# A change to a kernel

A Trainium2 kernel in raw Bass. Each change is traced through the code before it is run; then its result is given, and at the end why.

## The inputs

From the reference program:

~~~python
kernel_name = 'mk_flamingo_gated_d2_seqx_r4_8abd23'
~~~

The reference program's inputs, by name, type and shape:

~~~text
x: float32 [4, 1024, 256]
ctx_1024: float32 [4, 77, 256]
mask_BxS2_bk0: bool [4, 77]
g_xattn: float32 [2]
g_ffn: float32 [2]
L0_xattn_Wq: float32 [256, 256]
L0_xattn_bq: float32 [256]
L0_xattn_Wk: float32 [256, 256]
L0_xattn_bk: float32 [256]
L0_xattn_Wv: float32 [256, 256]
L0_xattn_bv: float32 [256]
L0_xattn_Wo: float32 [256, 256]
L0_xattn_bo: float32 [256]
L0_ffn_router_weight: float32 [8, 256]
L0_ffn_gate_up_proj: float32 [8, 256, 256]
L0_ffn_down_proj: float32 [8, 256, 128]
L0_ffn_shared_gate_w: float32 [512, 256]
L0_ffn_shared_up_w: float32 [512, 256]
L0_ffn_shared_down_w: float32 [256, 512]
L0_ffn_shared_expert_gate_w: float32 [1, 256]
L1_xattn_W_Q: float32 [256, 1024]
L1_xattn_W_K: float32 [256, 1024]
L1_xattn_W_V: float32 [256, 1024]
L1_xattn_W_O: float32 [1024, 256]
L1_ffn_gate_w: float32 [32, 256]
L1_ffn_w_gate_up: float32 [32, 256, 256]
L1_ffn_w_down: float32 [32, 128, 256]
L1_ffn_shared_w_gate_up: float32 [256, 256]
L1_ffn_shared_w_down: float32 [128, 256]
~~~

## The kernel

This version passes the check below. Parts that the changes do not touch are left out, as marked.

~~~python
from contextlib import ExitStack
import numpy as np
import concourse.bass as bass
from concourse import mybir
ALU = mybir.AluOpType
ACT = mybir.ActivationFunctionType
AX = mybir.AxisListType
F32 = mybir.dt.float32
BF16 = mybir.dt.bfloat16
I32 = mybir.dt.int32
F32R = mybir.dt.float32r
P = 128
B, L, D = 4, 1024, 256
S = 77
T = B * L
TILES = T // P
CHUNK = 512
CT = CHUNK // P
CHUNKS = T // CHUNK
KD = D // P
# ... lines 21 to 25 left out
K0 = 2
# ... lines 27 to 31 left out
HS = H1 * S
EPS = 1e-5
E1, K1, CAP = 32, 4, 256
SLOTS = E1 * CAP
ROW = 292
# ... lines 37 to 42 left out
def want(eng, sem, value):
    if isinstance(value, int) and value <= 0:
        return
    eng.wait_ge(sem, value)
# ... lines 47 to 55 left out
        self.eng, self.sem, self.base, self.i, self.local = eng, sem, 0, None, 0
# ... lines 57 to 63 left out
    def mark(self, ins):
        ins.then_inc(self.sem, 1)
        if self.i is None:
            self.base += 1
            return self.base
        self.local += 1
        return self.per * self.i + (self.base + self.local)
    def need(self, count):
        wait_apart(self.eng, self.sem, count, self.passed)
    def __call__(self, ins):
        self.need(self.mark(ins))
def build(nc, io):
    root = ExitStack()
    with root:
        def sem(name):
            return root.enter_context(nc.semaphore(name))
        def sb(name, shape, dt=F32, at=root):
            return at.enter_context(nc.sbuf_tensor(name, shape, dt))
        bank = root.enter_context(nc.psum_tensor("bank", [P, 8, 512], F32))
        x = sb("x_res", [P, TILES, D])
        ident = sb("ident", [P, P])
        gates = sb("gates", [P, 4])
        tg = sb("tanh_gates", [P, 4])
# ... lines 87 to 96 left out
        mv = sb("mv", [P, 2, CT, 2], at=early)
        veps = sb("veps", [P, 2, CT], at=early)
        rstd = sb("rstd", [P, 2, CT], at=early)
# ... lines 100 to 115 left out
        slots_d = nc.dram_tensor("slots_d", (CAP + SLOTS, ROW), F32, kind="Internal").ap()
        slots0_d = nc.dram_tensor("slots0_d", (PAD0 + 2 * P, ROW0), F32, kind="Internal").ap()
        y0_d = nc.dram_tensor("y0_d", (T * K0, D), F32, kind="Internal").ap()
        acc_d = nc.dram_tensor("acc_d", (T + 2 * P, D), F32, kind="Internal").ap()
        out = io["out"]
        x_v = io["x"].rearrange("(n p) d -> p n d", p=P)
        out_stored = sem("out_stored")
# ... lines 123 to 189 left out
        with one:
# ... lines 191 to 245 left out
            FOLD = ((6, 7), (2, 3))
# ... lines 247 to 579 left out
        with two:
# ... lines 581 to 701 left out
            with nc.Block() as block:
# ... lines 703 to 931 left out
                def _(dve):
# ... lines 933 to 982 left out
                    def weigh(c):
# ... lines 984 to 998 left out
                        rows = rows_of(c)
# ... lines 1000 to 1142 left out
                def _(pe):
                    def product3(to, a_hi, a_lo, b_hi, b_lo, start, stop):
                        pe.matmul(to, a_hi, b_hi, start=start, stop=False)
                        pe.matmul(to, a_hi, b_lo, start=False, stop=False)
                        return pe.matmul(to, a_lo, b_hi, start=False, stop=stop)
# ... lines 1148 to 1151 left out
                    def logits(c):
                        pe.wait_ge(ln_xT, 2 * (c + QB) + 2)
                        for t in range(CT):
                            for k in range(KD):
                                tok = slice(t * P, (t + 1) * P)
# ... lines 1157 to 1159 left out
                    def ranks(c):
                        pe.wait_ge(rank_ready, RANK + c + 1)
                        tiles = slice(c * CT, (c + 1) * CT)
                        to = bank[:, 1, 0:CT * E0]
# ... lines 1164 to 1169 left out
                    def gate_up(c, u):
                        g = SU * c + u
                        for half, free, done, to in ((0, sg_ready, gate_mm, 4), (1, prod_ready, up_mm, 6)):
                            want(pe, free, g - 1)
                            cols = slice((2 * (E0 + u) + half) * P, (2 * (E0 + u) + half + 1) * P)
# ... lines 1175 to 1178 left out
                    def down(c, u):
# ... lines 1180 to 1185 left out
                        cols = slice((E0 + u) * D, (E0 + u + 1) * D)
                        for t in range(CT):
                            tok = slice(t * P, (t + 1) * P)
# ... lines 1189 to 1232 left out
                    def block_gate_up(s):
# ... lines 1234 to 1238 left out
                        for b in range(2):
                            tok = slice(b * P, (b + 1) * P)
# ... lines 1241 to 1250 left out
                    def block_down(s):
# ... lines 1252 to 1255 left out
                        for b in range(2):
                            tok = slice(b * P, (b + 1) * P)
# ... lines 1258 to 1275 left out
        early.close()
        late = root.enter_context(ExitStack())
# ... lines 1278 to 1285 stand in the diff
            JL = HS - (JC - 1) * P
            SPLIT = [(0, 6), (6, 6), (12, 4)]
            HP = SPLIT[2][0]
            wqk_hi = sb("wqk_hi", [P, 2, KD, HS], F32R, at=three)
# ... lines 1290 to 1304 stand in the diff
                             veps=sb(f"veps_{s}", [P, 2, 1], at=three), rstd=sb(f"rstd_{s}", [P, 2, 1], at=three),
                             summed=sem(f"{s}_summed"), stats=sem(f"{s}_stats"), eps=sem(f"{s}_eps"),
                             ready=sem(f"{s}_rstd_ready"))
# ... lines 1308 to 1315 stand in the diff
            mx = sb("mx", [P, 2, H1], at=three)
            den = sb("den", [P, 2, 2, H1], at=three)
            lg1 = sb("lg1", [P, 2, E1], at=three)
# ... lines 1319 to 1323 left out
            cum = sb("cum", [P, 2, E1], BF16, at=three)
            ws1 = sb("ws1", [P, 2, 2], at=three)
            wn = sb("wn", [P, 2, E1], at=three)
# ... lines 1327 to 1336 stand in the diff
            c3, c3_zero = sem("consts3"), sem("consts3_zero")
            a_xn, a_T, a_xT = sem("a_xn"), sem("a_T"), sem("a_xT")
            e_mm, mx_ready, exp_done, att_ready = sem("e_mm"), sem("mx_ready"), sem("exp_done"), sem("att_ready")
            at_T, at_out, av_mm, av_added = sem("at_T"), sem("at_out"), sem("av_mm"), sem("av_added")
# ... lines 1341 to 1350 stand in the diff
            chunk_base = [0, 0, 0] + [moved_to[i] + 32 * len(range(i, BLOCKS, NY0)) for i in range(4)] + [32]
            first_base = [16 * (CHUNKS // 2), 16 * (CHUNKS // 2), 16, 96]
# ... lines 1353 to 1356 left out
            def tile(n):
                return x[:, n, :]
            with nc.Block() as block:
                @block.sync
                def _(sp):
                    y0_v = y0_d.rearrange("(n p k) d -> p n k d", p=P, k=K0)
                    def first_rows(n):
                        sp.dma_start(y0[:, n, :, :], y0_v[:, n, :, :]).then_inc(first_in[n], 16)
                    def load_scores(b):
                        for w, src in ((wqk_hi, wqk_hi_d), (wqk_lo, wqk_lo_d)):
                            sp.dma_start(w[:, b % 2, :, :].bitcast(F32), src[b].rearrange("(k p) n -> p k n", p=P)).then_inc(wqk_in, 16)
                    def load_values(b):
                        for w, src in ((vwo_hi, vwo_hi_d), (vwo_lo, vwo_lo_d)):
                            sp.dma_start(w[:, b % 2, 0:(JC - 1) * D].bitcast(F32).rearrange("p (j n) -> p j n", n=D),
                                         src[b, 0:(JC - 1) * P, :].rearrange("(j p) n -> p j n", p=P)).then_inc(vwo_in, 16)
                            sp.dma_start(w[0:JL, b % 2, (JC - 1) * D:].bitcast(F32), src[b, (JC - 1) * P:HS, :]).then_inc(vwo_in, 16)
# ... lines 1373 to 1375 left out
                    sp.dma_start(wr1[:], io["wr1"].rearrange("(k p) n -> p k n", p=P)).then_inc(w3_in, 16)
                    sp.dma_start(sgu[:], io["sgu1"].rearrange("(k p) n -> p k n", p=P)).then_inc(w3_in, 16)
                    sp.dma_start(sdn[:], io["sd1"]).then_inc(w3_in, 16)
# ... lines 1379 to 1381 left out
                    for n in range(TILES):
# ... lines 1383 to 1389 left out
                        if n == TILES - NB:
                            for e in range(NB):
# ... lines 1392 to 1398 stand in the diff
                def _(pool):
                    def add_experts(c, k):
                        if k:
                            pool.wait_ge(chunk_in[c], chunk_base[c] + 16)
                        elif c == CHUNKS - 1:
                            pool.wait_ge(ln["a"]["summed"], CT + 1)
                        pool.dma_start(x[:, c * CT:(c + 1) * CT, :],
                                       y0_d.rearrange("(n p k) d -> p n k d", p=P, k=K0)[:, c * CT:(c + 1) * CT, k, :],
                                       accum_op=ALU.add).then_inc(chunk_in[c], 16)
                    def rstd(s, n, par):
                        r = ln[s]
                        pool.wait_ge(r["stats"], n + 1)
                        pool.tensor_scalar_add(r["veps"][:, par, :], r["mv"][:, par, 1:2], EPS).then_inc(r["eps"], 1)
                        pool.wait_ge(r["eps"], n + 1)
                        pool.tensor_tensor(r["rstd"][:, par, :], r["veps"][:, par, :], neghalf[:, 0:1], ALU.pow)\
                            .then_inc(r["ready"], 1)
                    def first():
# ... lines 1416 to 1421 left out
                        pool.iota(outrow[:], pattern=[[P, TILES]], base=0, channel_multiplier=1).then_inc(c3, 1)
# ... lines 1423 to 1429 left out
                    def step(n, par, scores, values, routes, dispatch):
# ... lines 1431 to 1438 left out
                        if routes:
                            rstd("b", n - 2, par)
                        if dispatch:
# ... lines 1442 to 1453 stand in the diff
                        act.wait_ge(a_T, n + 1)
                        want(act, e_mm, 3 * (n - 1))
                        act.activation(xa_hi[:, par, :], bank[:, 6, D:2 * D], ACT.Copy).then_inc(a_hi, 1)
                    def first():
                        evict_a(0, 0)
                    def evict_att(n, g):
                        act.wait_ge(at_T, 3 * n + (g + 1))
                        want(act, av_mm, n)
# ... lines 1462 to 1469 stand in the diff
                        if a == 0:
                            want(act, last_ready, n - 1)
                        for i in range(count):
                            h = h0 + i
                            last = act.activation(att[:, par, h * S:(h + 1) * S], bank[:, a, i * S:(i + 1) * S], ACT.Exp,
# ... lines 1475 to 1505 stand in the diff
                    def experts_added(n):
                        if n < CT:
                            dve.wait_ge(first_in[n], first_base[n] + 16)
# ... lines 1509 to 1513 left out
                    def sums(s, n, par):
                        dve.bn_stats(ln[s]["bst"][:, par, :], tile(n)).then_inc(ln[s]["summed"], 1)
                    def stats(s, n, par):
                        dve.wait_ge(ln[s]["summed"], n + 1)
                        dve.bn_aggr(ln[s]["mv"][:, par, :], ln[s]["bst"][:, par, :]).then_inc(ln[s]["stats"], 1)
                    def norm_a(n, par):
                        dve.wait_ge(ln["a"]["ready"], n + 1)
                        want(dve, a_T, n - 1)
                        dve.tensor_scalar(xa[:, par, 0:D - 1], x[:, n, 0:D - 1], ln["a"]["mv"][:, par, 0:1],
                                          ln["a"]["rstd"][:, par, :], ALU.subtract, ALU.mult).then_inc(a_xn, 1)
                    def largest(n, par, a):
                        h, count = SPLIT[a]
                        dve.wait_ge(e_mm, 3 * n + a + 1)
                        want(dve, exp_done, 3 * n - 5 + a)
                        e = bank[:, a, 0:count * S].rearrange("p (h s) -> p h s", s=S)
                        dve.tensor_reduce(mx[:, par, h:h + count], e, AX.X, ALU.min).then_inc(mx_ready, 1)
                    def low_a(n, par):
                        dve.wait_ge(a_hi, n + 1)
                        want(dve, e_mm, 3 * (n - 1))
                        dve.tensor_tensor(xa_lo[:, par, :], bank[:, 6, D:2 * D], xa_hi[:, par, :].bitcast(F32), ALU.subtract)\
                           .then_inc(a_xT, 1)
                    def low_att(n, g):
                        dve.wait_ge(at_hi, 3 * n + (g + 1))
                        want(dve, av_mm, n)
# ... lines 1538 to 1544 stand in the diff
                        dve.wait_ge(exp_done, 3 * n + groups)
                        return chain.mark(dve.reciprocal(den[:, par, 1, h0:h1], den[:, par, 0, h0:h1]))
                    def scale_heads(par, h0, h1):
                        heads = att[:, par, h0 * S:h1 * S].rearrange("p (h s) -> p h s", s=S)
# ... lines 1549 to 1559 stand in the diff
                        sums("a", 0, 0)
                        stats("a", 0, 0)
# ... lines 1562 to 1568 left out
                    def step(n, par, scores, values, routes, dispatch):
                        m, mp, r = n - 3, 1 - par, n - 2
                        ahead = scores and n + 1 < TILES
                        later = scores and n + 2 < TILES
                        added = 2 <= n < TILES + 2
                        if added:
                            dve.wait_ge(av_mm, n - 1)
                            dve.tensor_tensor(tile(n - 2), tile(n - 2), bank[:, 5, 0:D], ALU.add).then_inc(av_added, 1)
# ... lines 1577 to 1580 left out
                        if added:
                            dve.wait_ge(av_added, n - 1)
                            sums("b", n - 2, par)
                        if dispatch:
                            chain.need(picked)
                            dve.scalar_tensor_tensor(slot[:, mp, :], far[:, mp, :], FAR, pos, ALU.mult, ALU.add)\
                               .then_inc(pos_read, 1)
                        if added:
                            stats("b", n - 2, par)
                        if dispatch:
                            dve.wait_ge(pos_read, m + 1)
# ... lines 1592 to 1596 left out
                        if dispatch:
                            chain.need(picked)
                            picked = chain.mark(dve.max(slot8[:, mp, :], slot[:, mp, :]))
                        if routes:
# ... lines 1601 to 1649 stand in the diff
                            dve.wait_ge(ew_ready, r + 1)
                            weight = chain.mark(dve.scalar_tensor_tensor(wn[:, par, :], mselb[:, par, :], 1.0, ew[:, par, :],
                                                                         ALU.mult, ALU.mult, accum_out=ws1[:, par, 0:1]))
                        if scores:
                            inv = inverse(n, par, 0, HP, 2)
                        if routes:
                            chain.need(weight)
                            weight = chain.mark(dve.reciprocal(ws1[:, par, 1:2], ws1[:, par, 0:1]))
                        if scores:
                            chain.need(inv)
# ... lines 1660 to 1672 stand in the diff
                        pe.matmul(to, a_hi, b_hi, start=start, stop=False)
                        pe.matmul(to, a_hi, b_lo, start=False, stop=False)
                        return pe.matmul(to, a_lo, b_hi, start=False, stop=stop)
                    def transpose_a(n, par):
# ... lines 1677 to 1679 left out
                        for k in range(KD):
                            last = pe.transpose(bank[:, 6, (KD + k) * P:(KD + k + 1) * P], xa[:, par, k * P:(k + 1) * P],
                                                ident[:])
                        last.then_inc(a_T, 1)
                    def first():
# ... lines 1685 to 1716 stand in the diff
                                pe.wait_ge(at_out, 3 * n + (j // 4 + 1))
                            w = min(P, HS - j * P)
# ... lines 1719 to 1721 left out
                        last.then_inc(av_mm, 1)
                    def step(n, par, scores, values, routes, dispatch):
# ... lines 1724 to 1766 stand in the diff
            BLK = CAP // P
            xg = sb("expert_rows", [P, NB, BLK, ROW], at=four)
            target = sb("target_rows", [P, NY, BLK], I32, at=four)
            spare = sb("spare_rows", [P, BLK], I32, at=four)
            xgT = sb("expert_rowsT", [P, 2, KD, CAP], at=four)
# ... lines 1772 to 1778 stand in the diff
            def experts_pipelined(step_fn):
                for s in range(E1 + 2):
                    step_fn(s, s % NB, s < E1, 1 <= s <= E1, s >= 2)
            with nc.Block() as block:
                @block.sync
                def _(sp):
# ... lines 1785 to 1790 left out
                    for e in range(NB, E1):
                        sp.wait_ge(targets, e - NB + 1)
                        sp.wait_ge(g_down, e - NB + 1)
                        sp.wait_ge(g_y, e - NB + 1)
# ... lines 1795 to 1806 stand in the diff
                            pool.indirect_dma_start(
# ... lines 1808 to 1820 stand in the diff
                        if hidden:
# ... lines 1822 to 1825 left out
                        if transposed:
                            act.wait_ge(g_T, s + 1)
# ... lines 1828 to 1833 stand in the diff
                    def step(s, j, transposed, hidden, output):
                        if hidden:
                            dve.wait_ge(g_silu, s)
                            want(dve, g_down, s - 2)
                            dve.tensor_tensor(hidT[:, (j + 1) % 2, :], sgE[:, (j + 1) % 2, :],
                                              bank[:, 2 + (j + 1) % 2, CAP:2 * CAP], ALU.mult).then_inc(g_hid, 1)
# ... lines 1840 to 1846 left out
                        if transposed:
                            dve.wait_ge(in4[j], 48 * (s // NB) + (base4[j] + 48))
# ... lines 1849 to 1856 stand in the diff
                        if transposed:
# ... lines 1858 to 1874 left out
                        if output:
# ... lines 1876 to 1878 left out
                            for b in range(BLK):
# ... lines 1880 to 1885 stand in the diff
    f = np.arange(L)
# ... lines 1887 to 1927 left out
~~~

## The check

Each version is built for the chip and then run in the instruction-level simulator with its race detector on. The run must end, and the outputs must be finite and agree with the reference within bounds. A version can fail by a data race, a semaphore race, a deadlock, NaN or inf, wrong values, a read of memory that it has not written, or a refusal by the build. The simulator fills memory that was never written with NaN and refuses most reads of bytes that still belong to an earlier tile.

## Change 1, to the kernel above

~~~diff
--- before.py
+++ after.py
@@ -1278,8 +1278,47 @@
         NB = 8
         wgu = sb("expert_gate_up", [P, NB, KD, 2 * P], at=late)
         wd = sb("expert_down", [P, NB, D], at=late)
+        xbT = sb("xbT", [P, KD, T], at=late)
+        sgu = sb("shared_gate_up", [P, KD, 2 * P], at=late)
+        sdn = sb("shared_down", [P, D], at=late)
+        shS = sb("shared_silu", [P, CHUNK], at=late)
+        actS = sb("shared_hidden", [P, CHUNK], at=late)
+        sh_mm, sh_silu, sh_hid, sh_down = sem("shared_mm"), sem("shared_silu_ready"), sem("shared_hid"), sem("shared_down_mm")
+        sh_out, SH = lg_out, CHUNKS
+        EARLY_SHARED = 3
         in4 = x_in
         base4 = [16 + 16 * len(range(j, BLOCKS, NX)) for j in range(NX)] + [16 + 32 * E0 // 2] * 2
+        def shared_banks(c):
+            return 2 * c if c < EARLY_SHARED else 6
+        def shared_up_job(pe, c):
+            at = shared_banks(c)
+            if c > EARLY_SHARED:
+                pe.wait_ge(sh_out, SH + c)
+            for half in range(2):
+                for k in range(KD):
+                    last = pe.matmul(bank[:, at + half, :], sgu[:, k, half * P:(half + 1) * P],
+                                     xbT[:, k, c * CHUNK:(c + 1) * CHUNK], start=k == 0, stop=k == KD - 1)
+            last.then_inc(sh_mm, 1)
+        def shared_silu_job(act, c):
+            act.wait_ge(sh_mm, c + 1)
+            want(act, sh_hid, c)
+            act.activation(shS[:], bank[:, shared_banks(c), :], ACT.Silu).then_inc(sh_silu, 1)
+        def shared_hidden_job(dve, c):
+            dve.wait_ge(sh_silu, c + 1)
+            want(dve, sh_down, c)
+            dve.tensor_tensor(actS[:], shS[:], bank[:, shared_banks(c) + 1, :], ALU.mult).then_inc(sh_hid, 1)
+        def shared_down_job(pe, c):
+            at = shared_banks(c)
+            pe.wait_ge(sh_hid, c + 1)
+            for t in range(CT):
+                last = pe.matmul(bank[:, at + t // 2, (t % 2) * D:(t % 2 + 1) * D], actS[:, t * P:(t + 1) * P], sdn[:],
+                                 start=True, stop=True)
+            last.then_inc(sh_down, 1)
+        def shared_out_job(dve, c):
+            at = shared_banks(c)
+            dve.wait_ge(sh_down, c + 1)
+            dve.tensor_scalar(x[:, c * CT:(c + 1) * CT, :], bank[:, at:at + 2, :].rearrange("p a (t n) -> p (a t) n", n=D),
+                              tg[:, 3:4], None, ALU.mult).then_inc(sh_out, 1)
         three = ExitStack()
         with three:
             JC = -(-HS // P)
@@ -1290,15 +1329,13 @@
             wqk_lo = sb("wqk_lo", [P, 2, KD, HS], F32R, at=three)
             vwo_hi = sb("vwo_hi", [P, 2, JC * D], F32R, at=three)
             vwo_lo = sb("vwo_lo", [P, 2, JC * D], F32R, at=three)
-            sgu = sb("shared_gate_up", [P, KD, 2 * P], at=three)
-            sdn = sb("shared_down", [P, D], at=three)
             wr1 = sb("wr1", [P, KD, E1], at=three)
             tri = sb("tri", [P, P], BF16, at=three)
             allone = sb("allone", [P, P], BF16, at=three)
             ebase = sb("ebase", [1, E1], BF16, at=three)
             full = sb("full", [P, E1], at=three)
             outrow = sb("outrow", [P, TILES], I32, at=three)
-            y0 = sb("first_expert_rows", [P, CT, K0, D], at=three)
+            y0 = xbT[:, KD - 1, T - CT * K0 * D:].rearrange("p (n k d) -> p n k d", n=CT, k=K0)
             ln = {}
             for s in "ab":
                 ln[s] = dict(bst=sb(f"bst_{s}", [P, 2, 6], at=three), mv=sb(f"mv_{s}", [P, 2, 2], at=three),
@@ -1308,8 +1345,7 @@
             xa = sb("xa", [P, 2, D], at=three)
             xa_hi = sb("xa_hi", [P, 2, KD * P], F32R, at=three)
             xa_lo = sb("xa_lo", [P, 2, KD * P], F32R, at=three)
-            rows = sb("rows", [P, 2, ROW], at=three)
-            xbT = sb("xbT", [P, 2, KD, P], at=three)
+            rows = sb("rows", [P, 3, ROW], at=three)
             att = sb("att", [P, 2, HS], at=three)
             attT_hi = sb("attT_hi", [P, JC * P], F32R, at=three)
             attT_lo = sb("attT_lo", [P, JC * P], F32R, at=three)
@@ -1327,10 +1363,7 @@
             far = sb("far", [P, 2, E1], at=three)
             slot = sb("slot", [P, 2, E1], at=three)
             slot8 = sb("slot8", [P, 2, 8], at=three)
-            place = sb("place", [P, 2, K1], I32, at=three)
-            thg = sb("thg", [P, 2, P], at=three)
-            hid = sb("hid", [P, 2, P], at=three)
-            actS = sb("actS", [P, 2, P], at=three)
+            place = sb("place", [P, 3, K1], I32, at=three)
             w3_in, wqk_in, vwo_in = sem("w3_in"), sem("wqk_in"), sem("vwo_in")
             a_hi, at_hi = sem("a_hi"), sem("at_hi")
             last_ready = sem("last_ready")
@@ -1341,10 +1374,8 @@
             b_xn, b_T, b_xT = sem("b_xn"), sem("b_T"), sem("b_xT")
             r_mm, r_out, ngm_ready, ew_ready, msel_ready = (sem("r_mm"), sem("r_out"), sem("ngm_ready"),
                                                             sem("ew_ready"), sem("msel_ready"))
-            thg_ready, actS_ready, sd_mm, sd_added = (sem("thg_ready"), sem("actS_ready"),
-                                                             sem("sd_mm"), sem("sd_added"))
             pos_mm, pos_read, place_ready = sem("pos_mm"), sem("pos_read"), sem("place_ready")
-            sent = [sem("sent0"), sem("sent1")]
+            sent = [sem("sent0"), sem("sent1"), sem("sent2")]
             d3 = sem("dve_steps_3")
             first_in = [*mt_in, htab_in, bo_in]
             chunk_in = [None, *y0_in, *moved, y0_in[0]]
@@ -1392,7 +1423,7 @@
                                 sp.dma_start(wgu[:, e, :, :], io["wgu1"][e].rearrange("(k p) n -> p k n", p=P))\
                                   .then_inc(in4[e], 16)
                                 sp.dma_start(wd[:, e, :], io["wd1"][e]).then_inc(in4[e], 16)
-                        sp.wait_ge(sd_added, n + 1)
+                        sp.wait_ge(av_added, n + 1)
                         sp.dma_start(out_v[:, n, :], x[:, n, :]).then_inc(out_stored, 16)
                     sp.wait_ge(out_stored, 16 * TILES)
                 @block.gpsimd
@@ -1442,12 +1473,12 @@
                             pool.wait_ge(place_ready, n - 2)
                             for k in range(K1):
                                 pool.indirect_dma_start(
-                                    slots_d, bass.IndirectOffsetOnAxis(ap=place[:, 1 - par, k:k + 1], axis=0),
-                                    rows[:, 1 - par, :], None, bounds_check=SLOTS + CAP - 1, oob_is_err=False)\
-                                    .then_inc(sent[1 - par], 16)
+                                    slots_d, bass.IndirectOffsetOnAxis(ap=place[:, n % 3, k:k + 1], axis=0),
+                                    rows[:, n % 3, :], None, bounds_check=SLOTS + CAP - 1, oob_is_err=False)\
+                                    .then_inc(sent[n % 3], 16)
                     steps_pipelined(first, step)
-                    for par in range(2):
-                        pool.wait_ge(sent[par], 16 * K1 * TILES // 2)
+                    for i in range(3):
+                        pool.wait_ge(sent[i], 16 * K1 * len(range(i, TILES, 3)))
                 @block.scalar
                 def _(act):
                     def evict_a(n, par):
@@ -1462,8 +1493,8 @@
                         if g < 2:
                             act.activation(attT_hi[:, 4 * g * P:4 * (g + 1) * P], bank[:, 3 + g, :], ACT.Copy).then_inc(at_hi, 1)
                         else:
-                            act.activation(attT_hi[:, 8 * P:9 * P], bank[:, 3, 0:P], ACT.Copy)
-                            act.activation(attT_hi[0:JL, 9 * P:10 * P], bank[0:JL, 3, P:2 * P], ACT.Copy).then_inc(at_hi, 1)
+                            act.activation(attT_hi[:, 8 * P:9 * P], bank[:, 7, 0:P], ACT.Copy)
+                            act.activation(attT_hi[0:JL, 9 * P:10 * P], bank[0:JL, 7, P:2 * P], ACT.Copy).then_inc(at_hi, 1)
                     def exps(n, par, a):
                         h0, count = SPLIT[a]
                         act.wait_ge(mx_ready, 3 * n + a + 1)
@@ -1475,31 +1506,30 @@
                                                   scale=-1.0, bias=mx[:, par, h:h + 1], accum_out=den[:, par, 0, h:h + 1])
                         last.then_inc(exp_done, 1)
                     def step(n, par, scores, values, routes, dispatch):
+                        if values:
+                            evict_att(n - 1, 0)
                         if scores:
                             exps(n, par, 0)
+                        if values:
+                            evict_att(n - 1, 1)
                         if routes:
                             act.wait_ge(b_T, n - 1)
-                            want(act, r_mm, n - 3)
-                            act.activation(xbT[:, par, :, :].rearrange("p k t -> p (k t)"), bank[:, 6, 0:D], ACT.Copy)\
-                               .then_inc(b_xT, 1)
-                        if values:
-                            evict_att(n - 1, 0)
-                            evict_att(n - 1, 1)
-                        if scores:
-                            exps(n, par, 1)
+                            act.activation(xbT[:, :, (n - 2) * P:(n - 1) * P], bank[:, 6, 0:D].rearrange("p (k t) -> p k t", k=KD),
+                                           ACT.Copy).then_inc(b_xT, 1)
                         if values:
                             evict_att(n - 1, 2)
                         if scores and n + 1 < TILES:
                             evict_a(n + 1, 1 - par)
+                        if scores:
+                            exps(n, par, 1)
                         if routes:
-                            act.wait_ge(r_out, n - 1)
-                            want(act, actS_ready, n - 3)
-                            act.activation(thg[:, par, :], bank[:, 7, 0:P], ACT.Tanh, scale=0.5).then_inc(thg_ready, 1)
                             act.wait_ge(ngm_ready, n - 1)
                             act.activation(ew[:, par, :], lg1[:, par, :], ACT.Exp, bias=ngm[:, par, :]).then_inc(ew_ready, 1)
                         if scores:
                             exps(n, par, 2)
                     steps_pipelined(first, step)
+                    for c in range(EARLY_SHARED):
+                        shared_silu_job(act, c)
                 @block.vector
                 def _(dve):
                     chain = Chain(dve, d3, passed)
@@ -1538,7 +1568,7 @@
                         for j, w, p1 in ((4 * g, 4, P),) if g < 2 else ((8, 1, P), (9, 1, JL)):
                             cols = slice(j * P, (j + w) * P)
                             at = (j - 4 * g) % 4 * P
-                            last = dve.tensor_tensor(attT_lo[0:p1, cols], bank[0:p1, 3 + g % 2, at:at + w * P],
+                            last = dve.tensor_tensor(attT_lo[0:p1, cols], bank[0:p1, (3, 4, 7)[g], at:at + w * P],
                                                      attT_hi[0:p1, cols].bitcast(F32), ALU.subtract)
                         last.then_inc(at_out, 1)
                     def inverse(n, par, h0, h1, groups):
@@ -1549,11 +1579,11 @@
                         over = den[:, par, 1, h0:h1].rearrange("p (h a) -> p h a", a=1).broadcast_to([P, h1 - h0, S])
                         return dve.tensor_tensor(heads, heads, over, ALU.mult)
                     def norm_b(n, par):
-                        want(dve, sent[par], 16 * K1 * (n // 2))
-                        dve.tensor_copy(rows[:, par, D:D + 1].bitcast(I32), outrow[:, n:n + 1])
+                        want(dve, sent[n % 3], 16 * K1 * (n // 3))
+                        dve.tensor_copy(rows[:, n % 3, D:D + 1].bitcast(I32), outrow[:, n:n + 1])
                         dve.wait_ge(ln["b"]["ready"], n + 1)
                         want(dve, b_T, n - 1)
-                        dve.tensor_scalar(rows[:, par, 0:D], tile(n), ln["b"]["mv"][:, par, 0:1], ln["b"]["rstd"][:, par, :],
+                        dve.tensor_scalar(rows[:, n % 3, 0:D], tile(n), ln["b"]["mv"][:, par, 0:1], ln["b"]["rstd"][:, par, :],
                                           ALU.subtract, ALU.mult).then_inc(b_xn, 1)
                     def first():
                         experts_added(0)
@@ -1601,49 +1631,36 @@
                             norm_b(r, par)
                         if dispatch:
                             chain.need(picked)
-                            want(dve, sent[mp], 16 * K1 * (m // 2))
-                            dve.tensor_copy(place[:, mp, :], slot8[:, mp, 0:K1]).then_inc(place_ready, 1)
+                            want(dve, sent[m % 3], 16 * K1 * (m // 3))
+                            dve.tensor_copy(place[:, m % 3, :], slot8[:, mp, 0:K1]).then_inc(place_ready, 1)
+                        if values:
+                            low_att(n - 1, 0)
                         if scores:
                             largest(n, par, 1)
-                            largest(n, par, 2)
-                        if dispatch:
-                            dve.wait_ge(sd_mm, m + 1)
-                            dve.scalar_tensor_tensor(tile(m), bank[:, 5, D:2 * D], tg[:, 3:4], tile(m), ALU.mult, ALU.add)\
-                               .then_inc(sd_added, 1)
                         if later:
                             experts_added(n + 2)
                             dve.wait_ge(a_xn, n + 1)
                             sums("a", n + 2, par)
-                        if values:
-                            low_att(n - 1, 0)
+                        if scores:
+                            largest(n, par, 2)
                         if later:
                             stats("a", n + 2, par)
                         if values:
                             low_att(n - 1, 1)
+                            low_att(n - 1, 2)
+                        if ahead:
+                            low_a(n + 1, 1 - par)
                         if routes:
                             dve.wait_ge(r_mm, r + 1)
                             dve.tensor_copy(lg1[:, par, :], bank[:, 7, 256:256 + E1]).then_inc(r_out, 1)
-                        if values:
-                            low_att(n - 1, 2)
-                        if routes:
                             dve.wait_ge(r_out, r + 1)
                             top4 = chain.mark(dve.max(t8[:, par, :], lg1[:, par, :]))
-                        if ahead:
-                            low_a(n + 1, 1 - par)
-                        if routes:
                             chain.need(top4)
                             dve.tensor_scalar(ngm[:, par, :], t8[:, par, 0:1], -1.0, None, ALU.mult).then_inc(ngm_ready, 1)
                             chain(dve.memset(t8[:, par, K1:8], SENTINEL))
                             took = chain.mark(dve.match_replace(tk[:, par, :], t8[:, par, :], lg1[:, par, :], NEG))
-                            dve.wait_ge(thg_ready, r + 1)
-                            want(dve, sd_mm, r - 1)
-                            half = chain.mark(dve.scalar_tensor_tensor(hid[:, par, :], thg[:, par, :], 1.0, bank[:, 7, 0:P],
-                                                                       ALU.add, ALU.mult))
                             chain.need(took)
                             took = chain.mark(dve.tensor_scalar(mselb[:, par, :], tk[:, par, :], NEG, None, ALU.is_equal))
-                            chain.need(half)
-                            dve.scalar_tensor_tensor(actS[:, par, :], hid[:, par, :], 0.5, bank[:, 7, P:2 * P],
-                                                     ALU.mult, ALU.mult).then_inc(actS_ready, 1)
                             chain.need(took)
                             dve.tensor_tensor(cum[:, 1 - par, :], cum[:, par, :], mselb[:, par, :], ALU.add)\
                                .then_inc(msel_ready, 1)
@@ -1660,13 +1677,18 @@
                             scale_heads(par, 0, HP).then_inc(att_ready, 1)
                         if routes:
                             chain.need(weight)
-                            chain.mark(dve.tensor_scalar(rows[:, par, D + 1:D + 1 + E1], wn[:, par, :], ws1[:, par, 1:2], tg[:, 3:4],
+                            chain.mark(dve.tensor_scalar(rows[:, r % 3, D + 1:D + 1 + E1], wn[:, par, :], ws1[:, par, 1:2], tg[:, 3:4],
                                                          ALU.mult, ALU.mult))
                         if scores:
                             inv = inverse(n, par, HP, H1, 3)
                             chain.need(inv)
                             scale_heads(par, HP, H1).then_inc(last_ready, 1)
                     steps_pipelined(first, step)
+                    for c in range(EARLY_SHARED):
+                        shared_hidden_job(dve, c)
+                    dve.wait_ge(out_stored, 16 * TILES)
+                    for c in range(EARLY_SHARED):
+                        shared_out_job(dve, c)
                 @block.tensor
                 def _(pe):
                     def product3(to, a_hi, a_lo, b_hi, b_lo, start, stop):
@@ -1685,32 +1707,32 @@
                         transpose_a(0, 0)
                         pe.wait_ge(w3_in, 48)
                         pe.wait_ge(c3, 8)
-                    def score(n, par):
-                        pe.wait_ge(wqk_in, 32 * (n // 8 + 1))
-                        pe.wait_ge(a_xT, n + 1)
-                        for a, (h, count) in enumerate(SPLIT):
-                            want(pe, exp_done, 3 * n + a - 2)
-                            cols = slice(h * S, (h + count) * S)
-                            to = bank[:, a, 0:count * S]
-                            for k in range(KD):
-                                tok = slice(k * P, (k + 1) * P)
-                                last = product3(to, xa_hi[:, par, tok], xa_lo[:, par, tok], wqk_hi[:, n // 8 % 2, k, cols],
-                                                wqk_lo[:, n // 8 % 2, k, cols], k == 0, k == KD - 1)
-                            last.then_inc(e_mm, 1)
+                    def score(n, par, a):
+                        if a == 0:
+                            pe.wait_ge(wqk_in, 32 * (n // 8 + 1))
+                            pe.wait_ge(a_xT, n + 1)
+                        want(pe, exp_done, 3 * n + a - 2)
+                        h, count = SPLIT[a]
+                        cols = slice(h * S, (h + count) * S)
+                        to = bank[:, a, 0:count * S]
+                        for k in range(KD):
+                            tok = slice(k * P, (k + 1) * P)
+                            last = product3(to, xa_hi[:, par, tok], xa_lo[:, par, tok], wqk_hi[:, n // 8 % 2, k, cols],
+                                            wqk_lo[:, n // 8 % 2, k, cols], k == 0, k == KD - 1)
+                        last.then_inc(e_mm, 1)
                     def transpose_att(n, par, g):
                         if g == 0:
                             pe.wait_ge(att_ready, n + 1)
                         if g == 1:
                             pe.wait_ge(last_ready, n + 1)
-                        want(pe, at_out, 3 * n + (g - 1 if g != 1 else -1))
+                        want(pe, at_out, 3 * (n - 1) + g + 1)
                         for j in range(4 * g, min(4 * g + 4, JC)):
                             w = min(P, HS - j * P)
-                            last = pe.transpose(bank[0:w, 3 + g % 2, (j % 4) * P:(j % 4 + 1) * P],
+                            last = pe.transpose(bank[0:w, (3, 4, 7)[g], (j % 4) * P:(j % 4 + 1) * P],
                                                 att[:, par, j * P:j * P + w], ident[:])
                         last.then_inc(at_T, 1)
                     def values_mm(n, par):
                         pe.wait_ge(vwo_in, 64 * (n // 8 + 1))
-                        want(pe, sd_added, n - 1)
                         want(pe, av_added, n)
                         for j in range(JC):
                             if j % 4 == 0:
@@ -1724,43 +1746,39 @@
                         m, mp, r = n - 3, 1 - par, n - 2
                         if dispatch:
                             pe.wait_ge(msel_ready, m + 1)
-                            pe.wait_ge(actS_ready, m + 1)
                             to = bank[:, 7, 288:288 + E1]
                             pe.matmul(to, tri[:], mselb[:, mp, :], start=True, stop=False)
                             pe.matmul(to, allone[:], cum[:, mp, :], start=False, stop=False)
                             pe.matmul(to, onerow[0:1, :], ebase[0:1, :], start=False, stop=True).then_inc(pos_mm, 1)
-                        if scores:
-                            score(n, par)
-                        if dispatch:
-                            pe.wait_ge(av_added, min(m + 2, TILES))
-                            pe.matmul(bank[:, 5, D:2 * D], actS[:, mp, :], sdn[:], start=True, stop=True).then_inc(sd_mm, 1)
+                        for a in range(3):
+                            if scores:
+                                score(n, par, a)
+                            if values and a < 2:
+                                transpose_att(n - 1, 1 - par, a)
                         if routes:
                             pe.wait_ge(b_xn, r + 1)
                             pe.wait_ge(a_xT, min(n + 1, TILES))
                             for k in range(KD):
-                                last = pe.transpose(bank[:, 6, k * P:(k + 1) * P], rows[:, par, k * P:(k + 1) * P], ident[:])
+                                last = pe.transpose(bank[:, 6, k * P:(k + 1) * P], rows[:, r % 3, k * P:(k + 1) * P], ident[:])
                             last.then_inc(b_T, 1)
-                        if values:
-                            transpose_att(n - 1, 1 - par, 0)
-                            transpose_att(n - 1, 1 - par, 1)
-                        if routes:
-                            pe.wait_ge(b_xT, r + 1)
-                            want(pe, pos_read, m + 1)
-                            for half in range(2):
-                                for k in range(KD):
-                                    last = pe.matmul(bank[:, 7, half * P:(half + 1) * P], sgu[:, k, half * P:(half + 1) * P],
-                                                     xbT[:, par, k, :], start=k == 0, stop=k == KD - 1)
-                            for k in range(KD):
-                                last = pe.matmul(bank[:, 7, 256:256 + E1], xbT[:, par, k, :], wr1[:, k, :],
-                                                 start=k == 0, stop=k == KD - 1)
-                            last.then_inc(r_mm, 1)
                         if values:
                             transpose_att(n - 1, 1 - par, 2)
                         if scores and n + 1 < TILES:
                             transpose_a(n + 1, 1 - par)
+                        if routes:
+                            pe.wait_ge(b_xT, r + 1)
+                            want(pe, pos_read, m + 1)
+                            for k in range(KD):
+                                last = pe.matmul(bank[:, 7, 256:256 + E1], xbT[:, k, r * P:(r + 1) * P], wr1[:, k, :],
+                                                 start=k == 0, stop=k == KD - 1)
+                            last.then_inc(r_mm, 1)
                         if values:
                             values_mm(n - 1, 1 - par)
                     steps_pipelined(first, step)
+                    for c in range(EARLY_SHARED):
+                        shared_up_job(pe, c)
+                    for c in range(EARLY_SHARED):
+                        shared_down_job(pe, c)
         four = ExitStack()
         with four:
             NY = 8
@@ -1772,7 +1790,15 @@
             sgE = sb("expert_silu", [P, 2, CAP], at=four)
             hidT = sb("expert_hiddenT", [P, 2, CAP], at=four)
             y = sb("expert_out", [P, NY, BLK, D], at=four)
+            other = sb("other_sum", [P, TILES, D], at=four)
+            other_in, other_base = first_in, [at + 16 for at in first_base]
+            def rows_part(sums, q):
+                return sums[0:T, :].rearrange("(n p) d -> p n d", p=P)[:, q * CT:(q + 1) * CT, :]
+            def shared_at(s, phase):
+                c = EARLY_SHARED + (s - 4) // 5
+                return c if s >= 4 and (s - 4) % 5 == phase and c < CHUNKS else None
             added4, spare_ready, merged = [sem("even_added"), sem("odd_added")], sem("spare_ready"), sem("merged")
+            summed = sem("summed")
             g_T, g_xT, g_mm, g_silu, g_hid, g_down, g_y, targets = (
                 sem("g_T"), sem("g_xT"), sem("g_mm"), sem("g_silu"), sem("g_hid"), sem("g_down"), sem("g_y"),
                 sem("targets"))
@@ -1795,12 +1821,17 @@
                         load_rows(e)
                         sp.dma_start(wgu[:, e % NB, :, :], io["wgu1"][e].rearrange("(k p) n -> p k n", p=P)).then_inc(in4[e % NB], 16)
                         sp.dma_start(wd[:, e % NB, :], io["wd1"][e]).then_inc(in4[e % NB], 16)
+                    sp.wait_ge(added4[0], 16 * BLK * (E1 // 2))
+                    acc_v = acc_d[0:T, :].rearrange("(n p) d -> p n d", p=P)
+                    for i in range(4):
+                        part = slice(2 * CT * i, 2 * CT * (i + 1))
+                        sp.dma_start(other[:, part, :], acc_v[:, part, :]).then_inc(other_in[i], 16)
                 @block.gpsimd
                 def _(pool):
                     pool.iota(spare[:], pattern=[[P, BLK]], base=T, channel_multiplier=1).then_inc(spare_ready, 1)
                     pool.wait_ge(out_stored, 16 * TILES)
                     for e in range(E1):
-                        total = (out, acc_d)[e % 2]
+                        total = (acc_d, out)[e % 2]
                         pool.wait_ge(g_y, e + 1)
                         want(pool, added4[e % 2], 16 * BLK * (e // 2))
                         for b in range(BLK):
@@ -1808,13 +1839,11 @@
                                 total, bass.IndirectOffsetOnAxis(ap=target[:, e % NY, b:b + 1], axis=0),
                                 y[:, e % NY, b, :], None, bounds_check=T + BLK * P - 1, oob_is_err=True,
                                 compute_op=ALU.add).then_inc(added4[e % 2], 16)
-                    for odd in range(2):
-                        pool.wait_ge(added4[odd], 16 * BLK * (E1 // 2))
-                    for q in range(4):
-                        part = slice(q * T // 4, (q + 1) * T // 4)
-                        pool.dma_start(out[part, :], acc_d[part, :], accum_op=ALU.add,
-                                       max_dma_last_dim=4096).then_inc(merged, 16)
-                    pool.wait_ge(merged, 64)
+                    pool.wait_ge(added4[1], 16 * BLK * (E1 // 2))
+                    for q in range(CHUNKS):
+                        pool.wait_ge(summed, q + 1)
+                        pool.dma_start(rows_part(out, q), x[:, q * CT:(q + 1) * CT, :], accum_op=ALU.add).then_inc(merged, 16)
+                    pool.wait_ge(merged, 16 * CHUNKS)
                 @block.scalar
                 def _(act):
                     def step(s, j, transposed, hidden, output):
@@ -1828,6 +1857,8 @@
                             want(act, g_mm, s - 1)
                             act.activation(xgT[:, j % 2, :, :].rearrange("p k t -> p (k t)"), bank[:, j % 2, :],
                                            ACT.Copy).then_inc(g_xT, 1)
+                        if shared_at(s, 0) is not None:
+                            shared_silu_job(act, shared_at(s, 0))
                     experts_pipelined(step)
                 @block.vector
                 def _(dve):
@@ -1849,8 +1880,17 @@
                             want(dve, added4[j % 2], 16 * BLK * ((s - NY) // 2 + 1))
                             dve.tensor_tensor(target[:, j % NY, :], xg[:, j, :, D:D + 1].bitcast(I32)
                                               .rearrange("p b a -> p (b a)"), spare[:], ALU.min).then_inc(targets, 1)
+                        if shared_at(s, 0) is not None:
+                            shared_hidden_job(dve, shared_at(s, 0))
+                        if shared_at(s, 1) is not None:
+                            shared_out_job(dve, shared_at(s, 1))
                     dve.wait_ge(spare_ready, 1)
                     experts_pipelined(step)
+                    for q in range(CHUNKS):
+                        dve.wait_ge(other_in[q // 2], other_base[q // 2] + 16)
+                        dve.wait_ge(sh_out, SH + q + 1)
+                        dve.tensor_tensor(x[:, q * CT:(q + 1) * CT, :], x[:, q * CT:(q + 1) * CT, :], other[:, q * CT:(q + 1) * CT, :], ALU.add)\
+                           .then_inc(summed, 1)
                 @block.tensor
                 def _(pe):
                     def step(s, j, transposed, hidden, output):
@@ -1880,6 +1920,10 @@
                                 last = pe.matmul(bank[:, 4 + q, b * D:(b + 1) * D], hidT[:, q, b * P:(b + 1) * P],
                                                  wd[:, m, :], start=True, stop=True)
                             last.then_inc(g_down, 1)
+                        if shared_at(s, 0) is not None:
+                            shared_up_job(pe, shared_at(s, 0))
+                        if shared_at(s, 1) is not None:
+                            shared_down_job(pe, shared_at(s, 1))
                     experts_pipelined(step)
         late.close()
 def hilbert_table():
~~~

### Trace

1. Hunks in order.
- Late scope: `xbT` becomes [P,2,4096]. `sgu`, `sdn`, `shS`, `actS` and five shared-expert jobs appear, on banks 0 to 5 for c<3 and on 6 and 7 afterwards. `sh_out` is `lg_out` with base 8.
- Scope three: `y0` aliases `xbT[:,1,2048:]`. `rows`, `place` and `sent` become three deep. `thg`, `hid`, the old `actS` and four semaphores go.
- sync: the store of tile n waits on `av_added`.
- gpsimd: the scatter uses index n % 3.
- scalar: evictions are reordered, and attention group 2 is read from bank 7.
- vector: reordered; group 2 comes from bank 7; shared jobs come at the end.
- tensor: scores and transposes interleave. Group 2 is written to bank 7, and the logits come after `transpose_a`.
- Block four: `other`, `summed`, parity of the totals swapped, shared jobs for c=3..7, final sum through x.

2. Space in scope three, bytes per partition.
- Score and value weights 39424+40960; small constants 1088; ln 160; xa group 6144; rows 3504; att and attT 20096.
- The remaining small tensors, with the five unseen lines taken as t8, ngm, ew, tk and mselb, are about 2380. That gives about 113750.
- Late is 24576+39936 = 64512. x with ident and gates is 33312. The sum is about 211580 against about 212,800.
- Root tensors in lines 87 to 96 are left out, so about 1,200 bytes remain for them. This is tight, but no printed line exceeds the limit.

3. Does the `y0` alias get overwritten early? `y0` holds rows for n<4, read by `experts_added(n + 2)` up to step 1. `xbT` columns from 2048 are first written for r=16, at step 18. The DVE work behind `b_xn` 17 follows those reads. Closed.

4. Three-deep rows. Tile m is dispatched at step m+3, so n%3 == m%3.
- For r=3 at step 5, `want(dve, sent[0], 64*1)` needs tile 0's four scatters, issued at step 3.
- For m=31, index 1 needs 64*10, and earlier tiles 1..28 are ten in number.
- Final waits: 11, 11 and 10 tiles of 64. They agree. A later tile's DMAs on one semaphore start only after `place_ready`, which follows the full earlier count.

5. Can the interleaving lock? At step n, PE's `score(n,par,1)` needs `exp_done` 3n-1, from step n-1. `transpose_att(n-1,..,1)` needs `last_ready` n, at the end of DVE's step n-1. b transposes need `norm_b`, which DVE reaches before `low_att`. ACT's `exps(n,par,1)` sits after `evict_a(n+1)`, whose `a_T` PE posts before the logits. DVE's `r_mm` wait comes after `low_a`. No cycle appears in the printed lines.

6. Bank 7 now has three tenants: group 2 at columns 0:256, logits at 256:288, positions at 288:320. Pairs that involve group 2 are taken in turn, because two engines may not be in one bank and quadrant together even at disjoint columns, as the Trainium skill's PSUM page states.
- Positions against group 2 of the previous step: PE waits `msel_ready` m+1. DVE posts it after `low_att(n-2,2)`, which followed `at_hi`. Ordered.
- DVE's read of positions against the group 2 transpose: PE passed `b_xn` r+1, and DVE waited `pos_read` m+1 before `norm_b`. Ordered.

7. Group 2 readers against the logits write, step n=10, r=8. PE runs `transpose_att(9, .., 2)` into `bank[0:w, 7, ...]` and `at_T` reaches 30. ACT may then begin `act.activation(attT_hi[:, 8 * P:9 * P], bank[:, 7, 0:P], ACT.Copy)`.
- PE goes on to `transpose_a(11)`, then `pe.wait_ge(b_xT, r + 1)`, which is 9, then `want(pe, pos_read, m + 1)`, which is 8, then the matmul into `bank[:, 7, 256:256 + E1]`.

8. What could hold that matmul until the readers finish? `b_xT` 9 is posted by ACT in step 10 before `evict_att(n - 1, 2)`, so it proves nothing about the bank 7 reads. `pos_read` 8 is older still. The wait on `at_out` 30 stands in `values_mm`, after the logits.
- `transpose_a`'s waits are in lines 1677 to 1679, left out and unchanged. They belong to a routine for bank 6, in code where group 2 lived in bank 3, and nothing printed makes them cover group 2.
- ACT's two Copies, and DVE's `low_att(9,2)` over `bank[0:p1, (3, 4, 7)[g], ...]`, are therefore unordered with PE's logits write.

9. Is this overlap real in time? After `at_T` 30, PE has two 128-column transposes before the logits. ACT has two Copies from bank 7, and DVE then makes two subtractions after `at_hi`. DVE's pass starts only when ACT's ends, so the readers hold the bank well past PE's short work. It recurs at each step with both routes and values, n=2..32.
- The old lines kept such pairs apart. `want(pe, sd_added, n - 1)` guarded columns 0:D of bank 5 against a read of D:2D. `act.wait_ge(r_out, n-1)` held ACT out of bank 7 until DVE had read the logits. The new group 2 placement has no counterpart.

10. Early shared jobs. PE writes banks 0 to 5 after step 34. Its `msel_ready` 32 follows DVE's read of bank 5 for tile 31 in step 33, and the last exps precede `last_ready`. x is overwritten only after `out_stored` reaches 512. Closed.

11. Block four. s=4,9,14,19,24 give c=3..7 on banks 6 and 7, while visible expert work uses 0 to 5. c>3 waits `sh_out` 8+c, that is, c earlier outputs. The base 8 rests on unseen `lg_out` increments.
- `other` loads follow `added4[0]` 512, all even experts. DVE waits base+32 in effect: one `y0` row load, then one `other` load.
- gpsimd adds into `out` after `added4[1]` 512 and `summed` q+1. The total is attention result + odd experts + even experts + gated shared. The arithmetic holds.

12. Weighing. The unordered bank 7 pair, PE logits write against the ACT and DVE group 2 reads, is the only fault found and is met from step 2 of block three. Remaining doubts are the tight space and whether disjoint columns are reported as a conflict; the old guards suggest they are. The forecast is a PSUM bank conflict, reported as a data race.

Verdict before the run: it fails with a data race (chance of passing: 22 in 100).

### Result

The version failed with a data race.

~~~text
PsumBankConflict: PSUM bank conflict (core 0): PE WRITE(bank) and the earlier Activation READ(bank) both use PSUM bank 7, partitions 0-31, and nothing orders them: the earlier instruction is Activation instruction #505 and engine PE is only synchronized with Activation instructions through #503.
Prior Instruction I-9563 : ACT Activation out=[dt.float32r@attT_hi_set+1152:[[1280, 80], [1, 128]]] in=[dt.float32@bank_set+3712:[[4096, 80], [1, 128]], 0, 1, 0] func=ActivationFunctionType.Copy  update:S[at_hi]++1
Current Instruction I-13348 :  PE Matmult wait:S[b_xT]>=1 out=[dt.float32@bank_set+3840:[[4096, 128], [1, 32]]] in=[dt.float32@wr1_set:[[64, 128], [1, 32]], dt.float32@xbT_set:[[8192, 128], [1, 128]]] start_tensor_calc=True stop_tensor_calc=False tile_size=(128, 128) tile_position=(0, 0) 
~~~

## Trying a fix

Steps 6 to 8 found this fault. PE's write at `bank_set+3840` is the first logits matmul with `b_xT` at 1; Activation #505, which reads `bank_set+3712` on 80 partitions, is group 2's second Copy. PE's knowledge stops at #503, so it needs `at_out` before the logits.

~~~diff
--- before.py
+++ after.py
@@ -1769,4 +1769,5 @@
                             pe.wait_ge(b_xT, r + 1)
                             want(pe, pos_read, m + 1)
+                            pe.wait_ge(at_out, 3 * min(n, TILES))
                             for k in range(KD):
                                 last = pe.matmul(bank[:, 7, 256:256 + E1], xbT[:, k, r * P:(r + 1) * P], wr1[:, k, :],
~~~

`low_att(n - 1, 2)` follows `at_hi` 3n and brings `at_out` to 3n, so one wait covers both readers. DVE reaches it before its `r_mm` wait, so no cycle appears; step 33 has no group 2, hence the cap at 96. `transpose_a` now precedes the `b_xT` wait and relies on left-out lines, but it ran in step 2 without a report. Later shared jobs and the unseen base of `lg_out` remain the main risk. Chance of passing: 81 in 100.

The patched version passed the check.

The run confirms that the bank 7 conflict is gone and that none it hid shows in the simulator; the patched version was not run on a chip. The patch cures the fault: `at_out` at 3n follows both engines' group 2 reads. Group 2 stays in bank 7; the overlap of those reads with the logits matmuls is given up. Whether `transpose_a` relies on its left-out lines cannot be checked here, since its waits are not printed, and no printed line shows another place to mend.

## Why change 1 failed

The columns are disjoint. The rule comes from the message and the Trainium skill's PSUM page: two engines in one bank and quadrant need ordering whatever the address. Before the change group 2 stood in bank 3, so its readers never shared bank 7 with the logits write. On a chip (not run), overlap would raise `PSUM_COLLISION` and can corrupt the read.

The trace in hindsight. The forecast was right. Step 8 decided it; its example, n=10 with `b_xT` 9 and `at_out` 30, recounts correctly, and step 12's "from step 2" matches the printed wait of 1. Step 8 rested partly on the left-out waits of `transpose_a`; the message settles that none of them reaches #505. Step 9's claim about how long the readers hold the bank was a timing guess, not tested. The result also settles step 12's doubt over disjoint columns. The patched version settles its doubt over tight space and, in the simulator, the orderings of steps 3 to 6, 10 and 11, with group 2 still in bank 7.

To carry over. When a change moves a PSUM tenant into another bank, pair each of its reads and writes with every access that another engine makes to the same bank and quadrant, disjoint columns and two reads included. Check that the later access of each pair is ordered after the earlier one: a semaphore posted earlier on the same engine, before that access, does not do it.
